# A change to a kernel

A Trainium2 kernel in Tile for eight cores. Each change is traced through the code before it is run; then its result is given, and at the end why.

## The inputs

From the reference program:

~~~python
kernel_name = 'mk_adj_preln_d1_adj_256_281715'
_drawn_inputs = setup_float32
def setup_float32(seed: int = 0):
    np.random.seed(seed)
    _w = jnp.asarray
    def _rec_inputs():
        import jax
        import jax.numpy as jnp
        _gk = jax.random.key(0)
        x = -0.0005207 + 1.001 * jax.random.normal(jax.random.fold_in(_gk, 1), (8192, 256), jnp.float32)
        _a = jax.random.bernoulli(jax.random.fold_in(_gk, 2), 0.00195312, (8192, 8192))
        _a = jnp.logical_or(_a, jnp.eye(8192, dtype=bool))
        _af = _a.astype(jnp.float32)
        adj = _af
        return x, adj
    x, adj = _rec_inputs()
    def _L0_gnn_setup():
        import jax, jax.numpy as jnp
        import numpy as np
        N = 8192
        F = 256
        NEG_INF = -9000000000000000.0
        ALPHA = 0.2
        THRESH = 1e-06
        key = jax.random.key(0)
        k1, k2, k3, k4 = jax.random.split(key, 4)
        x = jax.random.normal(k1, (N, F), jnp.float32)
        h0 = jax.random.normal(k2, (N, F), jnp.float32)
        limit = float(np.sqrt(6.0 / (2 * F + 1)) * 1.414)
        a = jax.random.uniform(k3, (2 * F, 1), jnp.float32, -limit, limit)
        temp = jnp.zeros((5,), jnp.float32)
        adj = jax.random.bernoulli(k4, 0.005, (N, N)).astype(jnp.float32)
        adj = jnp.maximum(adj, jnp.eye(N, dtype=jnp.float32))
        return {'x': x, 'h0': h0, 'a': a, 'temp': temp, 'adj': adj, 'l': 1}
    _L0_gnn_all = _L0_gnn_setup()
    _L0_gnn_in = {k: v for k, v in _L0_gnn_all.items() if k in ('h0', 'a', 'temp', )}
    del _L0_gnn_all
    return {
        "x": x,
        "adj": adj,
        "L0_gnn_h0": _L0_gnn_in["h0"],
        "L0_gnn_a": _L0_gnn_in["a"],
        "L0_gnn_temp": _L0_gnn_in["temp"],
    }
def setup_float32(seed=0):
    import zlib
    import numpy as np
    out = dict(_drawn_inputs(seed))
    spreads = {'L0_gnn_temp': (0.0, 0.8)}
    factors = {}
    for name, (base, spread) in spreads.items():
        noise = np.random.default_rng([zlib.crc32(name.encode()), seed]).standard_normal(out[name].shape)
        drawn = base * np.exp(spread * noise) if base else spread * noise
        out[name] = jnp.asarray(drawn.astype(out[name].dtype))
    for name, factor in factors.items():
        out[name] = (out[name] * factor).astype(out[name].dtype)
    return out
def setup_inputs():
    return {k: jnp.asarray(v).astype(jnp.bfloat16) for k, v in setup_float32(0).items()}
~~~

## The kernel

This version passes the check below.

~~~python
import math
import concourse.tile as tile
from concourse import bass, mybir
F32 = mybir.dt.float32
BF = mybir.dt.bfloat16
I16 = mybir.dt.int16
I32 = mybir.dt.int32
A = mybir.AluOpType
AF = mybir.ActivationFunctionType
AX = mybir.AxisListType
P = 128
F = 256
T = 8
R = 8
C = 64
HW = 258
EPS = 1e-5
THRESH = 1e-6
CLAMP = 20.0
LSC = -53.0 * math.log(2.0)
ND = 3
NSTEP = 8
def input_shard_spec():
    rows = ("core_a", "core_b", "hbm")
    return {
        "x": (rows, None),
        "adj": (rows, None),
        "L0_gnn_h0": (rows, None),
    }
def kernel(tc: tile.TileContext, ins: dict, outs: list) -> None:
    nc = tc.nc
    x, adj, h0, a_in, temp = (
        ins["x"], ins["adj"], ins["L0_gnn_h0"], ins["L0_gnn_a"], ins["L0_gnn_temp"])
    out = outs[0]
    groups = [list(range(8))]
    E = mybir.EngineType
    with tc.manual_schedule(engines={E.PE, E.Activation, E.DVE}), tc.sbuf_pool(name="wp", bufs=1) as wp, tc.sbuf_pool(name="cp", bufs=1) as cp, \
            tc.sbuf_pool(name="hp", bufs=1) as hp:
        W = [wp.tile([P, 8, T * P], BF, name=f"W{s}") for s in range(NSTEP)]
        rbc = cp.tile([P, T * P], BF, name="rbc")
        ident = cp.tile([P, P], F32, name="ident")
        identb = cp.tile([P, P], BF, name="identb")
        onec = cp.tile([P, 1], F32, name="onec")
        onesb = cp.tile([P, 32], BF, name="onesb")
        pack = cp.tile([P, 16], BF, name="pack")
        sel = cp.tile([P, 4], F32, name="sel")
        avec = cp.tile([P, C], F32, name="avec")
        bvec = cp.tile([P, C], F32, name="bvec")
        msgf = cp.tile([P, T * HW // 2], F32, name="msgf")
        coe = cp.tile([P, 8], F32, name="coe")
        kk = cp.tile([P, 8], F32, name="kk")
        inv = cp.tile([P, T], F32, name="inv")
        rs = cp.tile([P, T], F32, name="rs")
        cst = cp.tile([P, 4], F32, name="cst")
        msg = msgf[:].bitcast(BF)
        hv = msg.rearrange("p (t d) -> p t d", d=HW)
        hallf = hp.tile([P, R, T * HW // 2], F32, name="hallf")
        hall = hallf[:].bitcast(BF)
        def hslice(c):
            return hall[:, c // T, (c % T) * HW:(c % T) * HW + 257]
        def chunk_f32(q):
            return hallf[:, 2 * q:2 * q + 2, :].rearrange("p a b -> p (a b)").rearrange("p (r f) -> p r f", r=R)
        with tc.sbuf_pool(name="natd", bufs=5) as natd, tc.sbuf_pool(name="natp", bufs=3) as natp, \
                tc.psum_pool(name="trp", bufs=3) as trp, tc.psum_pool(name="pkp", bufs=1) as pkp:
            nats = {}
            signed = set()
            def load(t, s):
                pool = natd if t < ND else natp
                n = pool.tile([P, 1024], BF, name="nd" if t < ND else "np")
                nc.sync.dma_start(out=n[:], in_=adj[t * P:(t + 1) * P, s * 1024:(s + 1) * 1024])
                nats[t, s] = n
            def mask(t, s, eng):
                n = nats[t, s]
                if t < ND:
                    nc.vector.tensor_scalar(n[:], n[:], 0.0, 1.9921875, op0=A.is_gt, op1=A.mult)
                elif eng == "act":
                    nc.scalar.activation(n[:], n[:].bitcast(I16), AF.Sign, bias=cst[:, 2:3])
                    signed.add((t, s))
                else:
                    nc.vector.tensor_scalar(n[:], n[:], 0.0, None, op0=A.is_gt)
            with tc.sbuf_pool(name="s0", bufs=1) as s0:
                xs = s0.tile([P, T, F], BF, name="xs")
                xv = x.rearrange("(t p) d -> p t d", p=P)
                nc.sync.dma_start(out=xs[:, 0:4, :], in_=xv[:, 0:4, :])
                nc.scalar.dma_start(out=xs[:, 4:8, :], in_=xv[:, 4:8, :])
                abc = s0.tile([P, 2 * F], BF, name="abc")
                nc.scalar.dma_start(out=abc[:], in_=a_in.rearrange("k o -> o k").partition_broadcast(P))
                tb = s0.tile([P, 5], BF, name="tb")
                nc.scalar.dma_start(out=tb[:], in_=temp.rearrange("(o k) -> o k", o=1).partition_broadcast(P))
                for t in range(ND):
                    load(t, 0)
                for t in range(2):
                    load(t, 1)
                ones = s0.tile([P, P], F32, name="ones")
                nc.gpsimd.memset(ones[:], 1.0)
                nc.gpsimd.affine_select(out=ident[:], in_=ones[:], compare_op=A.is_equal, fill=0.0,
                                        base=0, pattern=[[-1, P]], channel_multiplier=1)
                nc.gpsimd.tensor_copy(identb[:], ident[:])
                nc.gpsimd.memset(cst[:, 0:1], LSC)
                nc.gpsimd.memset(cst[:, 1:2], EPS)
                nc.gpsimd.memset(cst[:, 2:3], -0.5)
                nc.gpsimd.memset(hv[:, :, F:F + 2], 1.0)
                nc.gpsimd.memset(onec[:], 0.5 / 32.0)
                nc.gpsimd.memset(onesb[:], 1.0)
                nc.gpsimd.memset(sel[:], 0.0)
                for g in range(ND):
                    nc.gpsimd.memset(sel[32 * g:32 * g + 32, g:g + 1], 0.5 / 32.0)
                pv = s0.tile([P, 8, 16], F32, name="pv")
                pk0 = s0.tile([P, 8, 16], F32, name="pk0")
                for k in range(8):
                    nc.gpsimd.memset(pv[:, k, :], float(2 ** k))
                nc.gpsimd.affine_select(out=pk0[:], in_=pv[:], compare_op=A.is_equal, fill=0.0,
                                        base=0, pattern=[[-16, 8], [-1, 16]], channel_multiplier=1)
                st = s0.tile([P, T, 6], F32, name="st")
                mv = s0.tile([P, T, 2], F32, name="mv")
                rstd = s0.tile([P, T], F32, name="rstd")
                nb = s0.tile([P, T], F32, name="nb")
                f1 = s0.tile([P, T], F32, name="f1")
                f2own = s0.tile([P, T], F32, name="f2own")
                junk = s0.tile([P, F], F32, name="junk")
                def stats(hf):
                    ts = slice(4 * hf, 4 * hf + 4)
                    for t in range(4 * hf, 4 * hf + 4):
                        nc.vector.bn_stats(st[:, t, :], xs[:, t, :])
                        nc.vector.bn_aggr(mv[:, t, :], st[:, t, :])
                    nc.scalar.activation(rstd[:, ts], mv[:, ts, 1], AF.Sqrt, bias=cst[:, 1:2])
                    nc.vector.reciprocal(rstd[:, ts], rstd[:, ts])
                    nc.vector.scalar_tensor_tensor(out=nb[:, ts], in0=mv[:, ts, 0], scalar=-1.0, in1=rstd[:, ts],
                                                   op0=A.mult, op1=A.mult)
                def act_h(t):
                    nc.scalar.activation(hv[:, t, 0:F], xs[:, t, :], AF.Relu, bias=nb[:, t:t + 1], scale=rstd[:, t:t + 1])
                def dve_h(t):
                    nc.vector.tensor_scalar(hv[:, t, 0:F], xs[:, t, :], rstd[:, t:t + 1], nb[:, t:t + 1], op0=A.mult, op1=A.add)
                    nc.vector.tensor_scalar(hv[:, t, 0:F], hv[:, t, 0:F], 0.0, None, op0=A.max)
                def dot(t, dst, o):
                    nc.vector.scalar_tensor_tensor(out=junk[:], in0=hv[:, t, 0:F], scalar=1.0, in1=abc[:, o:o + F],
                                                   op0=A.mult, op1=A.mult, accum_out=dst[:, t:t + 1])
                stats(0)
                for t in range(4):
                    act_h(t)
                stats(1)
                for t in (4, 5):
                    act_h(t)
                for t in range(3):
                    dot(t, f2own, F)
                for t in (6, 7):
                    dve_h(t)
                for t in (3, 6, 7, 4, 5):
                    dot(t, f2own, F)
                f2tp = pkp.tile([P, P], F32, name="pk")
                nc.tensor.transpose(f2tp[0:8, :], f2own[:], ident[:])
                f2t = s0.tile([8, P], F32, name="f2t")
                nc.vector.tensor_copy(f2t[:], f2tp[0:8, :])
                f2all = s0.tile([C, P], F32, name="f2all")
                with tc.collective(replica_groups=groups, shared_outs=[hallf[:], f2all[:]], sems=2) as cc:
                    i1 = cc.remote_dma_broadcast_einops(f2all[:], f2t[:], remote_sem=cc.sems[1], repeat="R t p -> S (R t) p")
                    i0 = cc.remote_dma_broadcast_einops(hallf[:], msgf[:], remote_sem=cc.sems[0], repeat="R p f -> S p R f")
                    cc.wait_inc(cc.sems[1], i1, acquire=[f2all[:]])
                    cc.wait_inc(cc.sems[0], i0, acquire=[hallf[:]])
                for t in range(T):
                    dot(t, f1, 0)
                f1c = s0.tile([P, T], F32, name="f1c")
                nc.vector.tensor_scalar(f1c[:], f1[:], 0.8, CLAMP, op0=A.mult, op1=A.min)
                nc.vector.tensor_scalar(f1c[:], f1c[:], -CLAMP, None, op0=A.max)
                for hf in range(2):
                    psf = trp.tile([P, 512], F32, name="tr")
                    for t in range(4):
                        tt = hf * 4 + t
                        nc.tensor.matmul(psf[:, t * P:(t + 1) * P], lhsT=f1c[:, tt:tt + 1].to_broadcast([P, P]), rhs=ident[:],
                                         start=True, stop=True)
                    nc.scalar.activation(rbc[:, hf * 512:(hf + 1) * 512], psf[:], AF.Exp)
                e = s0.tile([P, 5], F32, name="e")
                nc.scalar.activation(e[:], tb[:], AF.Exp, scale=-1.0)
                with nc.allow_low_precision("exact powers of two"):
                    nc.vector.tensor_reduce(out=pack[:], in_=pk0[:].rearrange("p k n -> p n k"), axis=AX.X, op=A.add)
                for t in range(ND):
                    mask(t, 0, "dve")
                f2p = pkp.tile([P, P], F32, name="pk")
                nc.tensor.transpose(f2p[:, 0:C], f2all[:], ident[0:C, 0:C])
                nc.scalar.activation(avec[:], f2p[:, 0:C], AF.Exp, bias=cst[:, 0:1])
                nc.scalar.activation(bvec[:], f2p[:, 0:C], AF.Exp, bias=cst[:, 0:1], scale=0.2)
                nc.vector.tensor_scalar(e[:], e[:], 1.0, None, op0=A.add)
                nc.vector.reciprocal(coe[:, 0:5], e[:])
                om = s0.tile([P, 5], F32, name="om")
                nc.vector.tensor_scalar(om[:], coe[:, 0:5], -1.0, 1.0, op0=A.mult, op1=A.add)
                nc.vector.tensor_copy(kk[:, 0:1], om[:, 2:3])
                nc.vector.tensor_tensor(kk[:, 1:2], om[:, 1:2], coe[:, 0:1], op=A.mult)
                nc.vector.tensor_tensor(kk[:, 2:3], om[:, 1:2], om[:, 0:1], op=A.mult)
                nc.vector.tensor_scalar(kk[:, 3:4], coe[:, 3:4], -1.0, None, op0=A.mult)
            with tc.sbuf_pool(name="w2p", bufs=4) as w2p, tc.sbuf_pool(name="pkip", bufs=3) as pkip, \
                    tc.sbuf_pool(name="s1b", bufs=1) as s1b, \
                    tc.psum_pool(name="accp", bufs=3) as accp, tc.psum_pool(name="sqp", bufs=1) as sqp:
                pkis = {}
                def pack_piece(t, s):
                    if s == 0:
                        pkis[t] = pkip.tile([P, C, 16], I16, name="pki")
                    n = nats.pop((t, s))
                    pk = pkp.tile([P, P], F32, name="pk")
                    for c in range(8):
                        nc.tensor.matmul(pk[:, c * 16:(c + 1) * 16], lhsT=n[:, c * P:(c + 1) * P], rhs=pack[:],
                                         start=True, stop=True)
                    dst = pkis[t][:, s * 8:(s + 1) * 8, :]
                    src = pk[:].rearrange("p (c k) -> p c k", k=16)
                    if (t, s) in signed:
                        nc.scalar.activation(dst, src, AF.Copy, scale=0.5, bias=127.5)
                    else:
                        nc.scalar.copy(dst, src)
                def square(t, s, eng):
                    w2 = w2p.tile([P, 8, P], BF, name="w2")
                    w = W[s][:, :, t * P:(t + 1) * P]
                    if eng == "act":
                        nc.scalar.activation(w2[:], w, AF.Square)
                    else:
                        nc.gpsimd.tensor_tensor(w2[:], w, w, op=A.mult)
                    return w2
                def l1(t, s, acc):
                    for c in range(8):
                        nc.tensor.matmul(acc[:, 0:257], lhsT=W[s][:, c, t * P:(t + 1) * P], rhs=hslice(s * 8 + c),
                                         start=(s == 0 and c == 0), stop=(s == NSTEP - 1 and c == 7))
                def epilogue(t, acc, ssum):
                    iv = inv[:, t:t + 1]
                    nc.vector.reciprocal(iv, acc[:, 256:257])
                    rst = rs[:, t:t + 1]
                    t1 = s1b.tile([P, 4], F32, name="t1")
                    nc.vector.tensor_tensor(t1[:, 0:1], iv, iv, op=A.mult)
                    nc.vector.tensor_tensor(rst, ssum, t1[:, 0:1], op=A.mult)
                    nc.vector.tensor_tensor(t1[:, 1:2], kk[:, 0:1], rst, op=A.subtract)
                    ft = s1b.tile([P, F], F32, name="ft")
                    nc.scalar.activation(ft[:], hv[:, t, 0:F], AF.Copy, scale=t1[:, 1:2])
                    nc.vector.scalar_tensor_tensor(out=ft[:], in0=acc[:, 0:F], scalar=iv, in1=ft[:], op0=A.mult, op1=A.add)
                    cl = s1b.tile([P, F], F32, name="cl")
                    nc.vector.tensor_scalar(cl[:], ft[:], THRESH, -THRESH, op0=A.min, op1=A.max)
                    nc.gpsimd.tensor_tensor(hv[:, t, 0:F], ft[:], cl[:], op=A.subtract)
                def sqevac(sq):
                    sqs = s1b.tile([P, 512], F32, name="sqs")
                    nc.scalar.copy(sqs[:], sq[:])
                    return sqs
                def sqsum(sqs, rhs):
                    ssum = pkp.tile([P, P], F32, name="pk")
                    n = rhs.shape[-1]
                    for k in range(4):
                        nc.tensor.matmul(ssum[:, 0:n], lhsT=sqs[:, k * P:(k + 1) * P], rhs=rhs, start=(k == 0), stop=(k == 3))
                    return ssum
                accs = [accp.tile([P, 512], F32, name="acc") for _ in range(ND)]
                sq = sqp.tile([P, 512], F32, name="sq")
                nc.vector.memset(sq[96:128, :], 0.0)
                def sqmm1(s, w2s):
                    for j in range(2):
                        for t in range(ND):
                            nc.tensor.matmul(sq[32 * t:32 * t + 32, :], lhsT=onesb[:], rhs=w2s[t][:, 4 * j:4 * j + 4, :],
                                             start=(s == 0 and j == 0), stop=(s == NSTEP - 1 and j == 1),
                                             tile_position=(0, 32 * t))
                nextload = [(t, s) for s in range(1, NSTEP) for t in range(ND)][2:]
                prev = None
                plist = [(t, s) for t in range(ND, 6) for s in range(NSTEP)]
                for s in range(NSTEP):
                    for c in range(8):
                        cc_ = s * 8 + c
                        nc.vector.tensor_scalar(W[s][:, c, :], rbc[:], avec[:, cc_:cc_ + 1], bvec[:, cc_:cc_ + 1],
                                                op0=A.mult, op1=A.max)
                    mine = plist[3 * s:3 * s + 3]
                    for ts in mine:
                        load(*ts)
                    w2s = []
                    for t in range(ND):
                        n = nats.pop((t, s))
                        tr = trp.tile([P, 1024], BF, name="tr")
                        for c in range(8):
                            nc.tensor.transpose(tr[:, c * P:(c + 1) * P], n[:, c * P:(c + 1) * P], identb[:])
                        w = W[s][:].bitcast(I32)[:, :, t * 64:(t + 1) * 64]
                        nc.vector.tensor_tensor(w, tr[:].bitcast(I32).rearrange("p (c i) -> p c i", i=64), w, op=A.bitwise_and)
                        if s + 1 < NSTEP:
                            mask(t, s + 1, "dve") if (t, s + 1) in nats else None
                        if nextload:
                            load(*nextload.pop(0))
                    if s + 1 < NSTEP:
                        mask(2, s + 1, "dve")
                    for t in range(ND):
                        w2s.append(square(t, s, "pool" if t == 0 or (t == 1 and s % 2) else "act"))
                        if t < len(mine):
                            mask(*mine[t], "act")
                    if prev is not None:
                        for t in range(ND):
                            l1(t, s - 1, accs[t])
                        sqmm1(s - 1, prev)
                    prev = w2s
                    for ts in mine:
                        pack_piece(*ts)
                for t in range(ND):
                    l1(t, NSTEP - 1, accs[t])
                sqmm1(NSTEP - 1, prev)
                def unpack_mult(t, b):
                    mb = s1b.tile([P, 16, P], I16, name="mb")
                    for k in range(8):
                        nc.vector.tensor_scalar(mb[:, :, k * 16:(k + 1) * 16], pkis[t][:, b * 16:(b + 1) * 16, :], 1 << k, None,
                                                op0=A.bitwise_and)
                    for g in range(2):
                        w = W[2 * b + g][:, :, t * P:(t + 1) * P]
                        nc.vector.tensor_tensor(w, mb[:, g * 8:(g + 1) * 8, :], w, op=A.mult)
                todo = []
                def finish_tile():
                    for fn in todo:
                        fn()
                    todo.clear()
                sqs0 = sqevac(sq)
                def first_epilogues():
                    ssum = sqsum(sqs0, sel[:, 0:ND])
                    for tt in range(ND):
                        epilogue(tt, accs[tt], ssum[:, tt:tt + 1])
                todo.append(first_epilogues)
                for t in range(ND, T):
                    acc = trp.tile([P, 512], F32, name="tr")
                    plist = [(t + 2, s) for s in range(NSTEP)] if 6 <= t + 2 < T else []
                    for b in range(4):
                        mine = plist[2 * b:2 * b + 2]
                        for ts in mine:
                            load(*ts)
                        unpack_mult(t, b)
                        if b == 2:
                            finish_tile()
                        w2s = [square(t, 2 * b, "act"), square(t, 2 * b + 1, "pool" if t < T - 1 else "act")]
                        for k, ts in enumerate(mine):
                            mask(*ts, "act" if k == 0 else "dve")
                        if b == 0:
                            sqt = sqp.tile([P, 512], F32, name="sq")
                        for s in (2 * b, 2 * b + 1):
                            l1(t, s, acc)
                        for g in range(4):
                            nc.tensor.matmul(sqt[32 * g:32 * g + 32, :], lhsT=onesb[:], rhs=w2s[g // 2][:, (g % 2) * 4:(g % 2) * 4 + 4, :],
                                             start=(b == 0), stop=(b == 3), tile_position=(0, 32 * g))
                        for ts in mine:
                            pack_piece(*ts)
                        if t == T - 1 and b == 0:
                            with tc.collective(replica_groups=groups, shared_outs=[chunk_f32(0)], sems=1) as cc:
                                i0 = cc.remote_dma_broadcast_einops(chunk_f32(0), msgf[:, 0:HW], remote_sem=cc.sems[0],
                                                                    repeat="R p f -> S p R f")
                                cc.wait_inc(cc.sems[0], i0, acquire=[chunk_f32(0)])
                    sqs = sqevac(sqt)
                    def last(t=t, acc=acc, sqs=sqs):
                        ssum = sqsum(sqs, onec[:, 0:1])
                        epilogue(t, acc, ssum[:, 0:1])
                    todo.append(last)
                finish_tile()
        with tc.sbuf_pool(name="s2", bufs=1) as s2, tc.sbuf_pool(name="s2b", bufs=2) as s2b, \
                tc.sbuf_pool(name="s3", bufs=2) as s3, tc.psum_pool(name="ac2", bufs=1) as ac2:
            xo = s2.tile([P, T, F], BF, name="xo")
            nc.scalar.dma_start(out=xo[:], in_=x.rearrange("(t p) d -> p t d", p=P))
            h0s = s2.tile([P, T, F], BF, name="h0s")
            nc.scalar.dma_start(out=h0s[:], in_=h0.rearrange("(t p) d -> p t d", p=P))
            rest = hallf[:, 2:8, :]
            with tc.collective(replica_groups=groups, shared_outs=[rest], sems=3) as cc:
                incs = []
                for q in range(1, 4):
                    incs.append(cc.remote_dma_broadcast_einops(chunk_f32(q), msgf[:, q * HW:(q + 1) * HW], remote_sem=cc.sems[q - 1],
                                                               repeat="R p f -> S p R f"))
                for q in range(1, 4):
                    cc.wait_inc(cc.sems[q - 1], incs[q - 1], acquire=[chunk_f32(q)])
            outown = s2.tile([P, T, F // 2], F32, name="outown")
            gg = s2.tile([P, T], F32, name="gg")
            al = s2.tile([P, T], F32, name="al")
            nc.vector.tensor_scalar(gg[:], rs[:], coe[:, 1:2], kk[:, 1:2], op0=A.mult, op1=A.add)
            nc.vector.tensor_scalar(al[:], gg[:], kk[:, 3:4], coe[:, 1:2], op0=A.mult, op1=A.add)
            nc.vector.tensor_tensor(al[:], al[:], inv[:], op=A.mult)
            be = s2.tile([P, T, F], F32, name="be")
            def feat(c):
                r, t = c // T, c % T
                q = t // 2
                v = hall[:, 2 * q:2 * q + 2, :].rearrange("p a b -> p (a b)")
                o = (r * 2 + t % 2) * HW
                return v[:, o:o + F]
            def l2(acc, t, q, first, last):
                cs = [r * T + 2 * q + j for r in range(R) for j in range(2)]
                for n, c in enumerate(cs):
                    nc.tensor.matmul(acc[:, 0:F], lhsT=W[c // 8][:, c % 8, t * P:(t + 1) * P], rhs=feat(c),
                                     start=(first and n == 0), stop=(last and n == 15))
            def fin(acc, t):
                nc.vector.scalar_tensor_tensor(out=outown[:, t, :].bitcast(BF), in0=acc[:, 0:F], scalar=al[:, t:t + 1], in1=be[:, t, :],
                                               op0=A.mult, op1=A.add)
            def prep(t):
                nc.vector.scalar_tensor_tensor(out=be[:, t, :], in0=h0s[:, t, :], scalar=kk[:, 2:3], in1=xo[:, t, :], op0=A.mult, op1=A.add)
                nc.vector.scalar_tensor_tensor(out=be[:, t, :], in0=hv[:, t, 0:F], scalar=gg[:, t:t + 1], in1=be[:, t, :], op0=A.mult, op1=A.add)
            def send(t0, n):
                ob = s3.tile([P, R, n * F // 2], F32, name="ob")
                with tc.collective(replica_groups=groups, shared_outs=[ob[:]], sems=1) as cc:
                    i0 = cc.remote_dma_broadcast_einops(ob[:], outown[:, t0:t0 + n, :].rearrange("p t d -> p (t d)"),
                                                        remote_sem=cc.sems[0], repeat="R p f -> S p R f")
                    cc.wait_inc(cc.sems[0], i0, acquire=[ob[:]])
                ov = out.rearrange("(r t p) d -> p r t d", p=P, t=T)
                for j in range(n):
                    eng = nc.sync if (t0 + j) % 2 == 0 else nc.scalar
                    eng.dma_start(out=ov[:, :, t0 + j, :], in_=ob[:, :, j * F // 2:(j + 1) * F // 2].bitcast(BF))
            for t in range(T):
                prep(t)
            acc4 = [ac2.tile([P, 512], F32, name=f"a{t}") for t in range(4)]
            for q in range(4):
                for t in range(4):
                    l2(acc4[t], t, q, q == 0, q == 3)
            for t in range(4):
                fin(acc4[t], t)
            send(0, 2)
            send(2, 2)
            for t in range(4, T):
                acc = ac2.tile([P, 512], F32, name=f"a{t}")
                for q in range(4):
                    l2(acc, t, q, q == 0, q == 3)
                fin(acc, t)
                send(t, 1)
~~~

## The check

Each version is built for the chip and then run in the instruction-level simulator with its race detector on. The run must end, and the outputs must be finite and agree with the reference within bounds. A version can fail by a data race, a semaphore race, a deadlock, NaN or inf, wrong values, a read of memory that it has not written, or a refusal by the build. The simulator fills memory that was never written with NaN and refuses most reads of bytes that still belong to an earlier tile. Tile gives a tile its slot at its first write; tiles of one tag take their slots in the order in which the code first writes them, while other ready work may be reordered; a deadlock over slots is found when the kernel is built.

## Change 1, to the kernel above

~~~diff
--- before.py
+++ after.py
@@ -60,8 +60,8 @@
             return hall[:, c // T, (c % T) * HW:(c % T) * HW + 257]
         def chunk_f32(q):
             return hallf[:, 2 * q:2 * q + 2, :].rearrange("p a b -> p (a b)").rearrange("p (r f) -> p r f", r=R)
-        with tc.sbuf_pool(name="natd", bufs=5) as natd, tc.sbuf_pool(name="natp", bufs=3) as natp, \
-                tc.psum_pool(name="trp", bufs=3) as trp, tc.psum_pool(name="pkp", bufs=1) as pkp:
+        with tc.sbuf_pool(name="natd", bufs=5) as natd, tc.sbuf_pool(name="natp", bufs=4) as natp, \
+                tc.psum_pool(name="trp", bufs=3) as trp, tc.psum_pool(name="pkp", bufs=4) as pkp:
             nats = {}
             signed = set()
             def load(t, s):
@@ -117,11 +117,12 @@
                 nb = s0.tile([P, T], F32, name="nb")
                 f1 = s0.tile([P, T], F32, name="f1")
                 f2own = s0.tile([P, T], F32, name="f2own")
-                junk = s0.tile([P, F], F32, name="junk")
+                junk = [s0.tile([P, F], F32, name=f"junk{k}") for k in range(4)]
                 def stats(hf):
                     ts = slice(4 * hf, 4 * hf + 4)
                     for t in range(4 * hf, 4 * hf + 4):
                         nc.vector.bn_stats(st[:, t, :], xs[:, t, :])
+                    for t in range(4 * hf, 4 * hf + 4):
                         nc.vector.bn_aggr(mv[:, t, :], st[:, t, :])
                     nc.scalar.activation(rstd[:, ts], mv[:, ts, 1], AF.Sqrt, bias=cst[:, 1:2])
                     nc.vector.reciprocal(rstd[:, ts], rstd[:, ts])
@@ -133,8 +134,11 @@
                     nc.vector.tensor_scalar(hv[:, t, 0:F], xs[:, t, :], rstd[:, t:t + 1], nb[:, t:t + 1], op0=A.mult, op1=A.add)
                     nc.vector.tensor_scalar(hv[:, t, 0:F], hv[:, t, 0:F], 0.0, None, op0=A.max)
                 def dot(t, dst, o):
-                    nc.vector.scalar_tensor_tensor(out=junk[:], in0=hv[:, t, 0:F], scalar=1.0, in1=abc[:, o:o + F],
+                    nc.vector.scalar_tensor_tensor(out=junk[t % 4][:], in0=hv[:, t, 0:F], scalar=1.0, in1=abc[:, o:o + F],
                                                    op0=A.mult, op1=A.mult, accum_out=dst[:, t:t + 1])
+                warm = pkp.tile([P, P], F32, name="pk")
+                for k in range(48):
+                    nc.tensor.matmul(warm[:], lhsT=ident[:], rhs=ident[:], start=True, stop=True)
                 stats(0)
                 for t in range(4):
                     act_h(t)
@@ -187,7 +191,7 @@
                 nc.vector.tensor_tensor(kk[:, 1:2], om[:, 1:2], coe[:, 0:1], op=A.mult)
                 nc.vector.tensor_tensor(kk[:, 2:3], om[:, 1:2], om[:, 0:1], op=A.mult)
                 nc.vector.tensor_scalar(kk[:, 3:4], coe[:, 3:4], -1.0, None, op0=A.mult)
-            with tc.sbuf_pool(name="w2p", bufs=4) as w2p, tc.sbuf_pool(name="pkip", bufs=3) as pkip, \
+            with tc.sbuf_pool(name="w2p", bufs=5) as w2p, tc.sbuf_pool(name="pkip", bufs=3) as pkip, \
                     tc.sbuf_pool(name="s1b", bufs=1) as s1b, \
                     tc.psum_pool(name="accp", bufs=3) as accp, tc.psum_pool(name="sqp", bufs=1) as sqp:
                 pkis = {}
@@ -217,7 +221,7 @@
                     for c in range(8):
                         nc.tensor.matmul(acc[:, 0:257], lhsT=W[s][:, c, t * P:(t + 1) * P], rhs=hslice(s * 8 + c),
                                          start=(s == 0 and c == 0), stop=(s == NSTEP - 1 and c == 7))
-                def epilogue(t, acc, ssum):
+                def epilogue(t, acc, ssum, tmp):
                     iv = inv[:, t:t + 1]
                     nc.vector.reciprocal(iv, acc[:, 256:257])
                     rst = rs[:, t:t + 1]
@@ -225,12 +229,12 @@
                     nc.vector.tensor_tensor(t1[:, 0:1], iv, iv, op=A.mult)
                     nc.vector.tensor_tensor(rst, ssum, t1[:, 0:1], op=A.mult)
                     nc.vector.tensor_tensor(t1[:, 1:2], kk[:, 0:1], rst, op=A.subtract)
-                    ft = s1b.tile([P, F], F32, name="ft")
-                    nc.scalar.activation(ft[:], hv[:, t, 0:F], AF.Copy, scale=t1[:, 1:2])
-                    nc.vector.scalar_tensor_tensor(out=ft[:], in0=acc[:, 0:F], scalar=iv, in1=ft[:], op0=A.mult, op1=A.add)
-                    cl = s1b.tile([P, F], F32, name="cl")
-                    nc.vector.tensor_scalar(cl[:], ft[:], THRESH, -THRESH, op0=A.min, op1=A.max)
-                    nc.gpsimd.tensor_tensor(hv[:, t, 0:F], ft[:], cl[:], op=A.subtract)
+                    ft = tmp[:, 0:F]
+                    nc.scalar.activation(ft, hv[:, t, 0:F], AF.Copy, scale=t1[:, 1:2])
+                    nc.vector.scalar_tensor_tensor(out=ft, in0=acc[:, 0:F], scalar=iv, in1=ft, op0=A.mult, op1=A.add)
+                    cl = tmp[:, F:2 * F]
+                    nc.vector.tensor_scalar(cl, ft, THRESH, -THRESH, op0=A.min, op1=A.max)
+                    nc.gpsimd.tensor_tensor(hv[:, t, 0:F], ft, cl, op=A.subtract)
                 def sqevac(sq):
                     sqs = s1b.tile([P, 512], F32, name="sqs")
                     nc.scalar.copy(sqs[:], sq[:])
@@ -252,40 +256,43 @@
                                              tile_position=(0, 32 * t))
                 nextload = [(t, s) for s in range(1, NSTEP) for t in range(ND)][2:]
                 prev = None
-                plist = [(t, s) for t in range(ND, 6) for s in range(NSTEP)]
+                plist = [[(t, s) for t in (3, 4)] for s in range(NSTEP)] + [[]]
+                for ts in plist[0]:
+                    load(*ts)
+                for ts in plist[0]:
+                    mask(*ts, "act")
                 for s in range(NSTEP):
+                    for ts in plist[s + 1]:
+                        load(*ts)
                     for c in range(8):
                         cc_ = s * 8 + c
                         nc.vector.tensor_scalar(W[s][:, c, :], rbc[:], avec[:, cc_:cc_ + 1], bvec[:, cc_:cc_ + 1],
                                                 op0=A.mult, op1=A.max)
-                    mine = plist[3 * s:3 * s + 3]
-                    for ts in mine:
-                        load(*ts)
-                    w2s = []
+                    trs = []
                     for t in range(ND):
                         n = nats.pop((t, s))
                         tr = trp.tile([P, 1024], BF, name="tr")
                         for c in range(8):
                             nc.tensor.transpose(tr[:, c * P:(c + 1) * P], n[:, c * P:(c + 1) * P], identb[:])
-                        w = W[s][:].bitcast(I32)[:, :, t * 64:(t + 1) * 64]
-                        nc.vector.tensor_tensor(w, tr[:].bitcast(I32).rearrange("p (c i) -> p c i", i=64), w, op=A.bitwise_and)
-                        if s + 1 < NSTEP:
-                            mask(t, s + 1, "dve") if (t, s + 1) in nats else None
+                        trs.append(tr)
                         if nextload:
                             load(*nextload.pop(0))
-                    if s + 1 < NSTEP:
-                        mask(2, s + 1, "dve")
+                    for ts in plist[s]:
+                        pack_piece(*ts)
+                    for ts in plist[s + 1]:
+                        mask(*ts, "act")
+                    w2s = []
                     for t in range(ND):
-                        w2s.append(square(t, s, "pool" if t == 0 or (t == 1 and s % 2) else "act"))
-                        if t < len(mine):
-                            mask(*mine[t], "act")
+                        w = W[s][:].bitcast(I32)[:, :, t * 64:(t + 1) * 64]
+                        nc.vector.tensor_tensor(w, trs[t][:].bitcast(I32).rearrange("p (c i) -> p c i", i=64), w, op=A.bitwise_and)
+                        w2s.append(square(t, s, "pool" if t == 0 else "act"))
+                        if s + 1 < NSTEP:
+                            mask(t, s + 1, "dve")
                     if prev is not None:
                         for t in range(ND):
                             l1(t, s - 1, accs[t])
                         sqmm1(s - 1, prev)
                     prev = w2s
-                    for ts in mine:
-                        pack_piece(*ts)
                 for t in range(ND):
                     l1(t, NSTEP - 1, accs[t])
                 sqmm1(NSTEP - 1, prev)
@@ -298,6 +305,7 @@
                         w = W[2 * b + g][:, :, t * P:(t + 1) * P]
                         nc.vector.tensor_tensor(w, mb[:, g * 8:(g + 1) * 8, :], w, op=A.mult)
                 todo = []
+                box = {}
                 def finish_tile():
                     for fn in todo:
                         fn()
@@ -306,11 +314,13 @@
                 def first_epilogues():
                     ssum = sqsum(sqs0, sel[:, 0:ND])
                     for tt in range(ND):
-                        epilogue(tt, accs[tt], ssum[:, tt:tt + 1])
+                        epilogue(tt, accs[tt], ssum[:, tt:tt + 1], sqs0)
                 todo.append(first_epilogues)
+                pend = []
                 for t in range(ND, T):
                     acc = trp.tile([P, 512], F32, name="tr")
-                    plist = [(t + 2, s) for s in range(NSTEP)] if 6 <= t + 2 < T else []
+                    sqt = None
+                    plist = [(t + 2, s) for s in range(NSTEP)] if t + 2 < T else []
                     for b in range(4):
                         mine = plist[2 * b:2 * b + 2]
                         for ts in mine:
@@ -321,25 +331,36 @@
                         w2s = [square(t, 2 * b, "act"), square(t, 2 * b + 1, "pool" if t < T - 1 else "act")]
                         for k, ts in enumerate(mine):
                             mask(*ts, "act" if k == 0 else "dve")
+                        for s in (2 * b, 2 * b + 1):
+                            l1(t, s, acc)
+                        for fn in pend:
+                            fn()
+                        pend.clear()
                         if b == 0:
                             sqt = sqp.tile([P, 512], F32, name="sq")
-                        for s in (2 * b, 2 * b + 1):
-                            l1(t, s, acc)
-                        for g in range(4):
-                            nc.tensor.matmul(sqt[32 * g:32 * g + 32, :], lhsT=onesb[:], rhs=w2s[g // 2][:, (g % 2) * 4:(g % 2) * 4 + 4, :],
-                                             start=(b == 0), stop=(b == 3), tile_position=(0, 32 * g))
                         for ts in mine:
                             pack_piece(*ts)
+                        def sqmm2(b=b, sqt=sqt, w2s=w2s):
+                            for g in range(4):
+                                nc.tensor.matmul(sqt[32 * g:32 * g + 32, :], lhsT=onesb[:],
+                                                 rhs=w2s[g // 2][:, (g % 2) * 4:(g % 2) * 4 + 4, :],
+                                                 start=(b == 0), stop=(b == 3), tile_position=(0, 32 * g))
+                        pend.append(sqmm2)
                         if t == T - 1 and b == 0:
                             with tc.collective(replica_groups=groups, shared_outs=[chunk_f32(0)], sems=1) as cc:
                                 i0 = cc.remote_dma_broadcast_einops(chunk_f32(0), msgf[:, 0:HW], remote_sem=cc.sems[0],
                                                                     repeat="R p f -> S p R f")
                                 cc.wait_inc(cc.sems[0], i0, acquire=[chunk_f32(0)])
-                    sqs = sqevac(sqt)
-                    def last(t=t, acc=acc, sqs=sqs):
-                        ssum = sqsum(sqs, onec[:, 0:1])
-                        epilogue(t, acc, ssum[:, 0:1])
-                    todo.append(last)
+                    def last(t=t, acc=acc, sqt=sqt):
+                        sqs = sqevac(sqt)
+                        box[t] = sqs
+                    def last2(t=t, acc=acc):
+                        ssum = sqsum(box[t], onec[:, 0:1])
+                        epilogue(t, acc, ssum[:, 0:1], box[t])
+                    pend.append(last)
+                    todo.append(last2)
+                for fn in pend:
+                    fn()
                 finish_tile()
         with tc.sbuf_pool(name="s2", bufs=1) as s2, tc.sbuf_pool(name="s2b", bufs=2) as s2b, \
                 tc.sbuf_pool(name="s3", bufs=2) as s3, tc.psum_pool(name="ac2", bufs=1) as ac2:
~~~

### Trace

1. The diff, hunk by hunk:
 - `natp` goes from 3 to 4 buffers, and `pkp` (PSUM, tag `pk`) from 1 to 4.
 - `junk` becomes four tiles, indexed `t % 4`. `bn_aggr` moves to its own loop.
 - 48 `warm` matmuls write a `pk` tile.
 - `w2p` goes from 4 to 5 buffers.
 - `epilogue` takes `tmp` and uses its halves as `ft` and `cl`. The two `s1b` tiles of those names go.
 - The first-phase loop is reordered: tiles 3 and 4 are loaded and masked one step ahead, transposes and ANDs sit in separate loops, and the squares are redistributed.
 - In the second phase tiles 5 to 7 are packed, the `sqmm2` matmuls are deferred through `pend`, and the evacuation goes through `box`.

2. SBUF per partition, main phase, small tiles rounded to 32 bytes.
 - `W` is 8 × 16384 = 131072.
 - `cp`: 2048 + 512 + 256 + 32 + 64 + 32 + 32 + 256 + 256 + 4128 + 5 × 32 = 7776, running 138848.
 - `hallf` 33024, running 171872. `natd` 10240, running 182112. `natp` 8192, running 190304.
 - `w2p` 10240, `pkip` 6144, `s1b` (`mb` 4096, `sqs` 2048, `t1` 32) 6176, total 212864.
 - 224 − 16 = 208 KiB is 212992, so 128 bytes remain. The 2048 from `ft` and `cl` pay for part of the growth.
 - The `s0` phase holds 190304 + about 12288, which is less. The last phase has no `nat` pools and stands near 208800.

3. PSUM in the main phase. Do four `pk` slots fit?
 - `trp` 3 × 2048 = 6144, `accp` 6144, `sqp` 2048, `pkp` 4 × 512 = 2048.
 - The sum is 16384, exactly the 16 KiB per partition. With `pk` slots packed by bytes there are 3 + 3 + 1 + 1 = 8 banks.
 - If each slot is rounded up to a bank, the count is 11 and the build refuses. The general pool description rounds PSUM tiles to a bank, and the printed lines do not show what `psum_pool` does. The kernel spells out `[P, 512]` for tiles that use 256 or 257 columns, which fits a pool that does not round. This stays the largest open risk.

4. If four `pk` slots share one bank, is accumulation safe?
 - The Trainium skill's PSUM page says a first matmul clears the written-bits of the whole bank over its quadrants.
 - Pack matmuls and `warm` are single groups with `start=True, stop=True`. Only `sqsum` accumulates, and its four matmuls are consecutive on PE, whose order is fixed by `manual_schedule`. No other `pk` group opens between them.
 - The same page makes a PE write beside a ScalarE read in one bank and quadrant a collision, as with `nc.scalar.copy(dst, src)` beside the next `pk` matmuls. Bank-level dependencies are generated by the framework; whether they reach from one `pk` tile to the next in a shared bank is open, as their code is not printed.

5. `warm` reads `ident`, written by the earlier `affine_select`, and nobody reads `warm`. The fp32 operands match those used for `psf`. `junk[t % 4]` is write-only. `bn_aggr(t)` still follows `bn_stats(t)`, and `rstd` follows both.

6. `natd` slots, five.
 - Before the loop: (0,0), (1,0), (2,0), (0,1), (1,1).
 - s=0: each tile's transposes free a slot, filled by (2,1), (0,2), (1,2). The masks of (0,1), (1,1), (2,1) then find loaded tiles.
 - s=3: three more. s=6: the 19th and last entry, (2,7), is loaded after the transposes of (0,6), before `mask(2, 7, "dve")`. s=7 masks nothing.
 - Every transpose reads a tile masked one step earlier, or in `s0` for s=0.

7. `natp` slots, four. (3,0) and (4,0) are loaded and signed before the loop, and s=0 loads (3,1), (4,1). At s=1 the slots of (3,0), (4,0) are free after their pack matmuls. `plist[8]` is empty. `signed` is set before each `pack_piece`, so the 0.5 and 127.5 correction matches.

8. Can the three `tr` tiles per step block? Transposes at s+1 wait for the ANDs at s. DVE reaches those after building `W[s]`, and needs only the transposes of s. PE issues all three transposes before anything depending on those ANDs. No cycle.

9. `w2` slots, five, with six tiles named across two steps.
 - The tile (s, 2) takes the slot of (s−1, 0), whose last reader is `sqmm1(s - 1, prev)`, later in the code but on PE.
 - ACT waits there; PE passes transposes s, pack s, `l1(s-1)`, `sqmm1(s-1)`, none needing a square of s. ACT has evacuated pack s before its squares. The wait ends.
 - In the second phase the live count is two old and two new, at most four.

10. `pend` and `sqt`, by hand.
 - t=3, b=0: nothing pends; `sqt` is named and `sqmm2(b=0)` queued with its own defaults. b=1 runs it with `start=True`. b=3 runs the b=2 piece.
 - t=4, b=0: the b=3 piece closes the group with `stop=True`, `last(3)` copies it into `box[3]`, and only then is a new `sqt` named. Its first write, at b=1, waits for that copy on the one `sq` slot.
 - t=4, b=2: `last2(3)` finds `box[3]`. After t=7 the remaining `pend` runs, then `finish_tile` handles tile 7.

11. `tmp` overwrite: does `ft` destroy data still needed? `sqsum` reads all 512 columns of `sqs` before `epilogue` starts, and its result lives in `ssum`. The ScalarE write over `tmp[:, 0:F]` is a tracked write-after-read on the PE matmuls. In `first_epilogues` tile 1 reuses `sqs0` after the GpSimd subtract of tile 0, again tracked. GpSimd touches SBUF only. The next `sqs`, at t+1 b=0, comes after the previous epilogue at b=2.

12. `pkis`: 3 and 4 fill two slots, 5 the third during t=3. 6, during t=4, takes the slot of 3 after its unpack; 7, during t=5, that of 4. All eight pieces precede each unpack.

13. The chunk 0 collective at t=7, b=0 still follows `l1(7, 0)` and `l1(7, 1)`, the last readers of `hallf` rows 0 and 1. Tiles 0 and 1 of `msgf` were final at t=3, b=2. The deferred `sqmm2` reads `w2`, not `hallf`.

14. Weighing: order, slots, closures and values all close. The riskiest new access is the fourfold `pk`, closed by 4 × 512 = 2048 bytes giving 16384 in all; a rounding of each slot to a bank would make it a build refusal. Next is a bank conflict inside the shared bank, then the SBUF margin of 128 bytes. The exact byte fits point to a pass.

Verdict before the run: it passes the check (chance of passing: 62 in 100).

### Result

The version was refused by the build.

~~~text
ValueError: Not enough space for pool "s1b" with 6.03125 kb per partition, max_allocated=0 in MemoryType.SB. There was 6 kb per partition left
Pool allocated at kernel.py:215
~~~

## Trying a fix

The message refuses pool "s1b": it needs 6.03125 kb per partition, 6176 bytes, and 6 kb, 6144 bytes, are left. The 6176 are `mb` 4096, `sqs` 2048 and `t1`, 16 bytes padded to 32. The change dropped `ft` and `cl`, 2048 bytes, but added one `natp` buffer and one `w2p` buffer, 4096 bytes. The pools before `s1b` recount to 206688, so the usable total is 212832, not the 212992 of step 2; what holds the other 160 bytes is not printed. A repair must supply 32 bytes. Returning a buffer would undo an intended line. `kk` has eight columns and only 0 to 3 are used, so `t1`, four fp32 values, fits in columns 4 to 7 and costs nothing.

~~~diff
--- before.py
+++ after.py
@@ -226,5 +226,5 @@
                     nc.vector.reciprocal(iv, acc[:, 256:257])
                     rst = rs[:, t:t + 1]
-                    t1 = s1b.tile([P, 4], F32, name="t1")
+                    t1 = kk[:, 4:8]
                     nc.vector.tensor_tensor(t1[:, 0:1], iv, iv, op=A.mult)
                     nc.vector.tensor_tensor(rst, ssum, t1[:, 0:1], op=A.mult)
~~~

`s1b` falls to 4096 + 2048 = 6144 bytes, exactly the 6 kb left; the message's fractions suggest that this figure is exact. Reuse of columns 4 and 5 stays ordered by tracked accesses, and columns 0 to 3 keep their values. The pools `accp` and `sqp` come after `s1b`, so the first refusal may hide a PSUM refusal if each of four `pk` slots takes a bank: 11 against 8. That remains the main risk. Chance of passing: 72 in 100.

The patched version was refused by the build.

~~~text
ValueError: Not enough space for pool "accp" with 6 kb per partition, max_allocated=0 in MemoryType.PSUM. There was 1 banks left
Pool allocated at kernel.py:196
~~~

### A second try, on top of the first

The first fault is gone: `s1b` was placed, and a second one that it hid now shows. The message says pool "accp" needs 6 kb of PSUM with 1 bank left. `accp` is three tiles of 2048 bytes, three banks. `trp` took three; with 1 of 8 left, `pkp` took four, one per 512-byte `pk` tile. The slots are rounded to banks, so step 3's sum of 16384 bytes does not hold. The change set this off with `pkp` `bufs=4`. The pools need 3 + 4 + 3 + 1 = 11 banks, so three must go. `accs` holds three live sums, `sqp` one, and `trp` three transposes issued before their ANDs. Only `pkp` can give three, since no code holds two unread `pk` tiles. It returns to one slot; the rest of the change stays.

~~~diff
--- before.py
+++ after.py
@@ -62,5 +62,5 @@
             return hallf[:, 2 * q:2 * q + 2, :].rearrange("p a b -> p (a b)").rearrange("p (r f) -> p r f", r=R)
         with tc.sbuf_pool(name="natd", bufs=5) as natd, tc.sbuf_pool(name="natp", bufs=4) as natp, \
-                tc.psum_pool(name="trp", bufs=3) as trp, tc.psum_pool(name="pkp", bufs=4) as pkp:
+                tc.psum_pool(name="trp", bufs=3) as trp, tc.psum_pool(name="pkp", bufs=1) as pkp:
             nats = {}
             signed = set()
~~~

The count becomes 3 + 1 + 3 + 1 = 8 banks, all of PSUM. The new risk is a cycle over one `pk` slot. The second pack of a step waits for the ScalarE copy of the first, and the squares ahead of that copy need only earlier `sqmm1` matmuls and ANDs. `ssum` is read by VectorE before later packs. `warm` has no reader and precedes `f2tp` on PE. These orders close; the exact SBUF fit was already accepted. Chance of passing: 85 in 100.

The patched version passed the check.

The run confirms that 6144 bytes for `s1b` fit exactly and that eight PSUM banks hold the main-phase pools; the patched version was not run on a chip. The patch cures both refusals. It gives up the four `pk` slots, so each `pk` tile again waits for the last read of the one before. The other hunks passed only together, and none is proven alone.

## Why change 1 failed

The rule is that a pool must fit in what the open pools leave, in SBUF bytes and in PSUM banks. For SBUF the rule and the limit come from the first message; the Trainium skill's SBUF page gives only ≈208 KiB per partition. In the first kernel `s1b` asked for 8224 bytes where 10240 were free, a margin of 2016. The change's net growth of 2048 exceeds that by 32.

For PSUM the rule is that each slot takes whole banks of 2 KiB, so four 512-byte tiles cost four banks. The second refusal bears this out, and the Trainium skill's PSUM page gives eight banks per partition. The first kernel used 3 + 1 + 3 + 1 = 8, with no margin: its single `pk` slot was what protected it. Any added slot in these pools had to be refused.

On a chip. The build refuses this version, so no program exists and nothing reaches a chip.

The trace in hindsight. Step 2 went wrong. It took "208 KiB is 212992" as an exact limit and left 128 bytes. The first message leaves 160 bytes fewer than that count; no printed line says what holds them. A margin of 128 bytes against an approximate limit could not close.

The step's comparison stopped at "pay for part of the growth"; it never drew the net of 2048 bytes. Step 14 then put the SBUF margin last and read close fits as evidence for a pass.

Step 3 asked the right question about `pk` and named the right count, 11, for slots rounded to a bank. It leaned towards byte packing because the kernel spells out `[P, 512]`, against the general description that rounds PSUM tiles to a bank. The second refusal settled it. Step 14 was wrong to call the fourfold `pk` closed by the byte sum of 16384. Step 4, on four slots in one bank, rested on the same assumption. The patched version keeps one slot.

To carry over. When a change adds buffers to nearly full SBUF, set the bytes added against the bytes returned, and treat a margin of a few hundred bytes under an approximate limit as an open risk of refusal. Count PSUM in whole banks per slot: where the pools open together already take all eight, one more slot that shares no other's bytes is refused however small its tile.
